# A change to a kernel

A Trainium2 kernel in Tile for eight cores. Each change is traced through the code before it is run; then its result is given, and at the end why.

## The inputs

From the reference program:

~~~python
kernel_name = 'mk_xattn_ffn_d1_seqx_r4_8e2e26'
~~~

The reference program's inputs, by name, type and shape, before any split over the cores:

~~~text
x: bfloat16 [4, 512, 256]
ctx_768: bfloat16 [4, 512, 192]
L0_xattn_Wq: bfloat16 [256, 256]
L0_xattn_bq: bfloat16 [256]
L0_xattn_Wk: bfloat16 [192, 256]
L0_xattn_bk: bfloat16 [256]
L0_xattn_Wv: bfloat16 [192, 256]
L0_xattn_bv: bfloat16 [256]
L0_ffn_Wr: bfloat16 [8, 256]
L0_ffn_W1: bfloat16 [8, 1024, 256]
L0_ffn_b1: bfloat16 [8, 1024]
L0_ffn_W2: bfloat16 [8, 256, 1024]
L0_ffn_b2: bfloat16 [8, 256]
~~~

## The kernel

This version passes the check below.

~~~python
import math
from contextlib import ExitStack
from concourse import mybir
from concourse.bass import MemoryType
from concourse.kernels.custom_comms.operand import get_peer_info
from concourse.libnrt import ArmIdentity
from concourse.masks import make_identity
BF = mybir.dt.bfloat16
F32 = mybir.dt.float32
U32 = mybir.dt.uint32
I32 = mybir.dt.int32
ACT = mybir.ActivationFunctionType
OP = mybir.AluOpType
AX = mybir.AxisListType
ENG = mybir.EngineType
C = 128
def input_shard_spec():
    return {
        "x": (("core_a", "core_b"), "hbm", None),
        "ctx_768": (("core_a", "core_b"), None, None),
    }
def kernel(tc, ins, outs):
    nc = tc.nc
    es = ExitStack()
    with es:
        es.enter_context(tc.manual_schedule(engines={ENG.PE, ENG.Activation, ENG.DVE, ENG.Pool, ENG.SP}))
        _body(tc, nc, ins, outs, es)
def _body(tc, nc, ins, outs, es):
    x, ctx = ins["x"], ins["ctx_768"]
    out = outs[0]
    cp = es.enter_context(tc.tile_pool(name="const", bufs=1))
    wp = es.enter_context(tc.tile_pool(name="work", bufs=3))
    pp = es.enter_context(tc.tile_pool(name="psum", bufs=1, space=MemoryType.PSUM))
    def ps(shape, dt, tag, bufs):
        return pp.tile(shape, dt, name=tag, tag=tag, bufs=bufs)
    def bank(tag, dt=F32):
        return ps([128, 512 if dt == F32 else 1024], dt, tag, 1)
    def tp():
        return bank("tp", BF)
    def mm():
        return ps([128, 512], F32, "mm", 3)
    V, S, P, T = nc.vector, nc.scalar, nc.gpsimd, nc.tensor
    ctx_sb = cp.tile([128, 4, 192], BF, name="ctx_sb")
    nc.sync.dma_start(out=ctx_sb[:], in_=ctx[0].rearrange("(p j) t -> p j t", j=4))
    x_sb = cp.tile([128, 2, 256], BF, name="x_sb")
    nc.sync.dma_start(out=x_sb[:], in_=x[0].rearrange("(p j) h -> p j h", j=2))
    wk = cp.tile([96, 2, 256], BF, name="wk")
    nc.sync.dma_start(out=wk[:], in_=ins["L0_xattn_Wk"][:, :].rearrange("(c p) h -> p c h", p=96))
    wq = cp.tile([128, 2, 256], BF, name="wq")
    nc.sync.dma_start(out=wq[:], in_=ins["L0_xattn_Wq"][:, :].rearrange("(c p) h -> p c h", p=128))
    wv = cp.tile([96, 2, 264], BF, name="wv")
    nc.sync.dma_start(out=wv[:, :, 0:256], in_=ins["L0_xattn_Wv"][:, :].rearrange("(c p) h -> p c h", p=96))
    rows = cp.tile([128, 776], BF, name="rows")
    bk, bq, bv = rows[:, 0:256], rows[:, 256:512], rows[:, 512:776]
    wr = cp.tile([8, 256], BF, name="wr")
    vb = cp.tile([64, 128], BF, name="vb")
    b2_sb = cp.tile([128, 256], BF, name="b2_sb")
    w1flat = ins["L0_ffn_W1"][:, :, :].rearrange("e m h -> (e m) h")
    w2flat = ins["L0_ffn_W2"][:, :, :].rearrange("e h m -> (e h) m")
    w1T, w2T = [None] * 8, [None] * 8
    for e0, n in ((0, 1), (1, 2), (3, 2), (5, 2), (7, 1)):
        a = cp.tile([128, 2, n * 1024], BF, name=f"w1T{e0}")
        nc.sync.dma_start_transpose(out=a[:], in_=w1flat[e0 * 1024:(e0 + n) * 1024])
        b = cp.tile([128, 8, n * 256], BF, name=f"w2T{e0}")
        nc.sync.dma_start_transpose(out=b[:], in_=w2flat[e0 * 256:(e0 + n) * 256])
        for i in range(n):
            w1T[e0 + i] = a[:, :, i * 1024:(i + 1) * 1024]
            w2T[e0 + i] = b[:, :, i * 256:(i + 1) * 256]
    S.preload_act_table_set("natural_log_exp_and_others")
    zc = cp.tile([128, 512], BF, name="zc")
    V.memset(zc[:], 0.0)
    V.memset(rows[:], 0.0)
    eps = cp.tile([128, 1], F32, name="eps")
    V.memset(eps[:], 1e-5)
    ln16 = cp.tile([128, 1], F32, name="ln16")
    V.memset(ln16[:], -math.log(16.0))
    zero1 = cp.tile([128, 1], F32, name="zero1")
    V.memset(zero1[:], 0.0)
    e0 = cp.tile([128, 1], BF, name="e0")
    V.memset(e0[:], 0.0)
    V.memset(e0[0:1], 1.0)
    one0 = cp.tile([128, 128], BF, name="one0")
    V.memset(one0[:], 0.0)
    V.memset(one0[0:1], 1.0)
    stdp = cp.tile([128, 2, 128], BF, name="stdp")
    V.memset(stdp[:], 0.0)
    Gb = cp.tile([128, 2, 128], BF, name="Gb")
    V.memset(Gb[:], 0.0)
    V.memset(b2_sb[:], 0.0)
    ident = cp.tile([128, 128], BF, name="ident")
    make_identity(nc, ident[:])
    P.dma_start(out=bk[0:1], in_=ins["L0_xattn_bk"][None, :])
    P.dma_start(out=bq[0:1], in_=ins["L0_xattn_bq"][None, :])
    cd = cp.tile([128, 2, 128], BF, name="cd")
    P.memset(cd[:], -1.0 / 256.0)
    P.affine_select(out=cd[:, 0], in_=cd[:, 0], compare_op=OP.not_equal, fill=255.0 / 256.0, base=0, pattern=[[-1, 128]], channel_multiplier=1)
    P.dma_start(out=wr[:], in_=ins["L0_ffn_Wr"][:, :])
    P.dma_start(out=bv[0:1, 0:256], in_=ins["L0_xattn_bv"][None, :])
    P.dma_start(out=vb[:], in_=ins["L0_ffn_b1"][:, :].rearrange("e (c p) -> (e c) p", p=128))
    P.dma_start(out=b2_sb[0:8], in_=ins["L0_ffn_b2"][:, :])
    u2 = cp.tile([128, 2, 128], BF, name="u2")
    iota8 = cp.tile([128, 8], F32, name="iota8")
    iodd = cp.tile([128, C], BF, name="iodd")
    P.iota(iota8[:], [[1, 8]], base=0, channel_multiplier=0, allow_small_or_imprecise_dtypes=True)
    P.iota(iodd[:], [[2, C]], base=1, channel_multiplier=0, allow_small_or_imprecise_dtypes=True)
    P.memset(u2[:], 2.0)
    P.affine_select(out=u2[:, 0], in_=u2[:, 0], compare_op=OP.is_ge, fill=0.0, base=0, pattern=[[1, 128]], channel_multiplier=-1)
    P.affine_select(out=u2[:, 0], in_=u2[:, 0], compare_op=OP.not_equal, fill=1.0, base=0, pattern=[[1, 128]], channel_multiplier=-1)
    onesq = cp.tile([128, 128], BF, name="onesq")
    P.memset(onesq[:], 1.0)
    hTs = [cp.tile([128, 8, C], BF, name=f"hT{i}") for i in range(3)]
    for i in range(3):
        P.memset(hTs[i][:], 0.0)
    every = [cp.tile([128, 8, 256], BF, name=f"every{j}") for j in range(2)]
    for j in range(2):
        P.memset(every[j][:], 0.0)
    def dummy(n, t, cols=512):
        for i in range(n):
            T.matmul(t[:, 0:cols], lhsT=zc[:, 0:128], rhs=zc[:, 0:cols], start=True, stop=True)
    dummy(5, mm())
    ctxT = cp.tile([96, 2, 512], BF, name="ctxT")
    for c in range(2):
        t = bank(("tp", "y")[c], BF)
        for j in range(4):
            T.transpose(out=t[0:96, j * 128:(j + 1) * 128], in_=ctx_sb[:, j, c * 96:(c + 1) * 96], identity=ident[:])
        S.copy(out=ctxT[:, c], in_=t[0:96, 0:512])
    xT = cp.tile([128, 2, 256], BF, name="xT")
    tx = bank("g", BF)
    for j in range(2):
        for ic in range(2):
            T.transpose(out=tx[:, ic * 256 + j * 128: ic * 256 + (j + 1) * 128], in_=x_sb[:, j, ic * 128:(ic + 1) * 128], identity=ident[:])
    st = cp.tile([128, 2, 6], F32, name="st")
    mv = cp.tile([128, 2, 2], F32, name="mv")
    lnv = cp.tile([128, 2], F32, name="lnv")
    rs16 = cp.tile([128, 2], F32, name="rs16")
    for j in range(2):
        V.bn_stats(out=st[:, j], in_=x_sb[:, j])
    for j in range(2):
        V.bn_aggr(out=mv[:, j], in_=st[:, j])
    S.activation(out=lnv[:], in_=mv[:, :, 1], func=ACT.Ln, bias=eps[:])
    S.activation(out=stdp[:, :, 0], in_=lnv[:], func=ACT.Exp, scale=0.5, bias=zero1[:])
    V.tensor_copy(out=xT[:].rearrange("p a b -> p (a b)"), in_=tx[:, 0:512])
    wqc = cp.tile([128, 2, 256], BF, name="wqc")
    for c in range(2):
        w_ps = mm()
        T.matmul(w_ps[:, 0:256], lhsT=cd[:, 0], rhs=wq[:, c], start=True, stop=False)
        T.matmul(w_ps[:, 0:256], lhsT=cd[:, 1], rhs=wq[:, 1 - c], start=False, stop=True)
        if c == 0:
            V.tensor_copy(out=wqc[:, c], in_=w_ps[:, 0:256])
        else:
            S.copy(out=wqc[:, c], in_=w_ps[:, 0:256])
    cak = cp.tile([128, 2], F32, name="cak")
    kb_ps = bank("o0")
    for c in range(2):
        T.matmul(kb_ps[:, c:c + 1], lhsT=bk[:, c * 128:(c + 1) * 128], rhs=e0[:], start=True, stop=True)
    V.tensor_copy(out=cak[:], in_=kb_ps[:, 0:2])
    kT = cp.tile([128, 2, 512], BF, name="kT")
    srow = cp.tile([128, 256], BF, name="srow")
    t = tp()
    for hc in range(2):
        k_ps = mm()
        for c in range(2):
            T.matmul(k_ps[:], lhsT=wk[:, c, hc * 128:(hc + 1) * 128], rhs=ctxT[:, c], start=c == 0, stop=c == 1)
        if hc == 0:
            for j in range(2):
                T.transpose(out=t[:, j * 128:(j + 1) * 128], in_=stdp[:, j], identity=ident[:])
            S.activation(out=kT[:, 0], in_=k_ps[:], func=ACT.Identity, bias=cak[:, 0:1])
            V.tensor_copy(out=srow[:], in_=t[:, 0:256])
        else:
            V.tensor_scalar(out=kT[:, 1], in0=k_ps[:], scalar1=cak[:, 1:2], scalar2=None, op0=OP.add)
    qT = cp.tile([128, 2, 256], BF, name="qT")
    for hc in range(2):
        q_ps = mm() if hc == 0 else bank("g")
        for ic in range(2):
            T.matmul(q_ps[:, 0:256], lhsT=wqc[:, ic, hc * 128:(hc + 1) * 128], rhs=xT[:, ic], start=ic == 0, stop=False)
        T.matmul(q_ps[:, 0:256], lhsT=bq[:, hc * 128:(hc + 1) * 128], rhs=srow[:], start=False, stop=True)
        if hc == 0:
            S.copy(out=qT[:, 0], in_=q_ps[:, 0:256])
        else:
            V.tensor_copy(out=qT[:, 1], in_=q_ps[:, 0:256])
    S.activation(out=rs16[:], in_=lnv[:], func=ACT.Exp, scale=-0.5, bias=ln16[:])
    nmax = cp.tile([128, 2], F32, name="nmax")
    nb = cp.tile([128, 2], F32, name="nb")
    ssum = cp.tile([128, 2], F32, name="ssum")
    rsum = cp.tile([128, 2], F32, name="rsum")
    wrT = cp.tile([128, 2, 8], BF, name="wrT")
    wvT = cp.tile([128, 2, 192], BF, name="wvT")
    cav = cp.tile([128, 2], F32, name="cav")
    bvb = cp.tile([128, 2, 128], BF, name="bvb")
    wrc = cp.tile([128, 2, 16], BF, name="wrc")
    cb = cp.tile([128, 64], F32, name="cb")
    sps, psb, pn = [], [], []
    for j in range(2):
        s_ps = mm()
        for hc in range(2):
            T.matmul(s_ps[:], lhsT=qT[:, hc, j * 128:(j + 1) * 128], rhs=kT[:, hc], start=hc == 0, stop=hc == 1)
        sps.append(s_ps)
    dmm = mm()
    twv = bank("y", BF)
    for hc in range(2):
        for c in range(2):
            T.transpose(out=twv[:, hc * 192 + c * 96:hc * 192 + (c + 1) * 96], in_=wv[:, c, hc * 128:(hc + 1) * 128], identity=ident[0:96, 0:96])
    for ic in range(2):
        T.transpose(out=twv[:, 384 + ic * 8:392 + ic * 8], in_=wr[:, ic * 128:(ic + 1) * 128], identity=ident[0:8, 0:8])
    g_ps = bank("g")
    for c in range(2):
        T.matmul(g_ps[:, 16 + c:17 + c], lhsT=bv[:, c * 128:(c + 1) * 128], rhs=e0[:], start=True, stop=True)
    tb = bank("tp", BF)
    T.transpose(out=tb[:, 0:64], in_=vb[:], identity=ident[0:64, 0:64])
    S.copy(out=wrT[:].rearrange("p a b -> p (a b)"), in_=twv[:, 384:400])
    S.copy(out=wvT[:].rearrange("p a b -> p (a b)"), in_=twv[:, 0:384])
    for j in range(2):
        V.tensor_reduce(out=nmax[:, j:j + 1], in_=sps[j][:], axis=AX.X, op=OP.max, negate=True)
        V.tensor_tensor(out=nb[:, j:j + 1], in0=nmax[:, j:j + 1], in1=rs16[:, j:j + 1], op=OP.mult)
        p_sb = cp.tile([128, 512], BF, name=f"p_sb{j}")
        S.activation(out=p_sb[:], in_=sps[j][:], func=ACT.Exp, scale=rs16[:, j:j + 1], bias=nb[:, j:j + 1], accum_out=ssum[:, j:j + 1])
        psb.append(p_sb)
        pn.append(cp.tile([128, 512], BF, name=f"pn{j}"))
    def normalize(j):
        V.reciprocal(out=rsum[:, j:j + 1], in_=ssum[:, j:j + 1])
        V.tensor_scalar(out=pn[j][:], in0=psb[j][:], scalar1=rsum[:, j:j + 1], scalar2=None, op0=OP.mult)
    os_ = []
    def o_pre(j):
        o_ps = bank(("o0", "o1")[j])
        T.matmul(o_ps[:, 0:264], lhsT=one0[:], rhs=bv, start=True, stop=False)
        T.matmul(o_ps[:, 0:256], lhsT=ident[:], rhs=x_sb[:, j], start=False, stop=False)
        os_.append(o_ps)
    def o_log(j):
        for k, lhs in enumerate((xT[:, 0, j * 128:(j + 1) * 128], xT[:, 1, j * 128:(j + 1) * 128], bvb[:, 0], bvb[:, 1])):
            for hl in range(2):
                T.matmul(os_[j][:, 256:264], lhsT=lhs, rhs=wrc[:, k % 2, hl * 8:hl * 8 + 8], start=False, stop=False)
    o_pre(0)
    for c in range(2):
        T.matmul(g_ps[:, c * 8:c * 8 + 8], lhsT=cd[:, 0], rhs=wrT[:, c], start=True, stop=False)
        T.matmul(g_ps[:, c * 8:c * 8 + 8], lhsT=cd[:, 1], rhs=wrT[:, 1 - c], start=False, stop=True)
    g3 = g_ps[:, 0:16].rearrange("p (a b) -> p a b", a=2)
    V.tensor_copy(out=wrc[:, :, 0:8], in_=g3)
    V.tensor_tensor(out=wrc[:, :, 8:16], in0=g3, in1=wrc[:, :, 0:8], op=OP.subtract)
    V.tensor_copy(out=cav[:], in_=g_ps[:, 16:18])
    for ic in range(2):
        P.tensor_copy(out=bvb[:, ic], in_=cav[:, ic:ic + 1].to_broadcast([128, 128]))
    S.copy(out=cb[:], in_=tb[:, 0:64])
    normalize(0)
    pT = cp.tile([128, 2, 512], BF, name="pT")
    aT = cp.tile([96, 2, 2, 128], BF, name="aT")
    st2 = cp.tile([128, 2, 6], F32, name="st2")
    mv2 = cp.tile([128, 2, 2], F32, name="mv2")
    rstd2 = cp.tile([128, 2], F32, name="rstd2")
    nmr = cp.tile([128, 2], F32, name="nmr")
    z = cp.tile([128, 2, 256], BF, name="z")
    v8 = cp.tile([128, 2, 8], F32, name="v8")
    i8 = cp.tile([128, 2, 8], U32, name="i8")
    eq = cp.tile([128, 2, 2, 8], BF, name="eq")
    dd = cp.tile([128, 2], F32, name="dd")
    th = cp.tile([128, 2], F32, name="th")
    g12 = cp.tile([128, 2, 2], F32, name="g12")
    ga = cp.tile([128, 2, 8], F32, name="ga")
    G = cp.tile([128, 2, 8], F32, name="G")
    asl = cp.tile([128, 2, 8], F32, name="asl")
    lnv2 = cp.tile([128, 2], F32, name="lnv2")
    def p_transposes(j):
        t = bank(("tp", "y")[j], BF)
        for kc in range(4):
            T.transpose(out=t[:, kc * 128:(kc + 1) * 128], in_=pn[j][:, kc * 128:(kc + 1) * 128], identity=ident[:])
        return t
    def a_mm(j):
        a_ps = mm()
        for c in range(2):
            for kc in range(4):
                T.matmul(a_ps[0:96, c * 128:(c + 1) * 128], lhsT=ctx_sb[:, kc, c * 96:(c + 1) * 96], rhs=pT[:, j, kc * 128:(kc + 1) * 128], start=kc == 0, stop=kc == 3)
        return a_ps
    def o_mm(j):
        for c in range(2):
            T.matmul(os_[j][:, 0:264], lhsT=aT[:, j, c], rhs=wv[:, c], start=False, stop=c == 1)
    o_pre(1)
    dummy(2, dmm)
    w_ps = bank("y")
    for c in range(2):
        for hc in range(2):
            T.matmul(w_ps[0:96, c * 8:c * 8 + 8], lhsT=wvT[:, hc, c * 96:(c + 1) * 96], rhs=wrc[:, hc, 0:8], start=hc == 0, stop=hc == 1)
    t0 = p_transposes(0)
    S.copy(out=pT[:, 0], in_=t0[:, 0:512])
    o_log(0)
    V.tensor_copy(out=wv[:, :, 256:264], in_=w_ps[0:96, 0:16].rearrange("p (a b) -> p a b", a=2))
    normalize(1)
    t1 = p_transposes(1)
    a0 = a_mm(0)
    V.tensor_copy(out=pT[:, 1], in_=t1[:, 0:512])
    S.copy(out=aT[:, 0].rearrange("p a b -> p (a b)"), in_=a0[0:96, 0:256])
    o_log(1)
    a1 = a_mm(1)
    o_mm(0)
    S.copy(out=aT[:, 1].rearrange("p a b -> p (a b)"), in_=a1[0:96, 0:256])
    o_mm(1)
    dummy(6, dmm)
    def rst(j):
        S.activation(out=lnv2[:, j:j + 1], in_=mv2[:, j, 1:2], func=ACT.Ln, bias=eps[:])
        S.activation(out=rstd2[:, j:j + 1], in_=lnv2[:, j:j + 1], func=ACT.Exp, scale=-0.5, bias=zero1[:])
    for j in range(2):
        V.bn_stats(out=st2[:, j], in_=os_[j][:, 0:256])
        V.max(out=v8[:, j], in_=os_[j][:, 256:264])
        V.bn_aggr(out=mv2[:, j], in_=st2[:, j])
        V.max_index(out=i8[:, j], in_max=v8[:, j], in_values=os_[j][:, 256:264])
        V.tensor_tensor(out=eq[:, j], in0=iota8[:, None, :].to_broadcast([128, 2, 8]), in1=i8[:, j, 0:2, None].to_broadcast([128, 2, 8]), op=OP.is_equal)
        rst(j)
    V.tensor_scalar(out=z[:, 0], in0=os_[0][:, 0:256], scalar1=mv2[:, 0, 0:1], scalar2=rstd2[:, 0:1], op0=OP.subtract, op1=OP.mult)
    V.scalar_tensor_tensor(out=nmr[:, 1:2], in0=mv2[:, 1, 0:1], scalar=-1.0, in1=rstd2[:, 1:2], op0=OP.mult, op1=OP.mult)
    S.activation(out=z[:, 1], in_=os_[1][:, 0:256], func=ACT.Identity, bias=nmr[:, 1:2], scale=rstd2[:, 1:2])
    S.preload_act_table_set("gelu_and_others")
    a_ps = mm()
    for j in range(2):
        for jj in range(j + 1):
            T.matmul(a_ps[:, j * 16:j * 16 + 16], lhsT=u2[:, int(jj < j)], rhs=eq[:, jj].rearrange("p a b -> p (a b)"), start=jj == 0, stop=jj == j)
    for j in range(2):
        T.matmul(a_ps[:, 32:48], lhsT=onesq[:], rhs=eq[:, j].rearrange("p a b -> p (a b)"), start=j == 0, stop=j == 1)
    V.tensor_reduce(out=asl[:], in_=a_ps[:, 0:32].rearrange("p (j k e) -> p j e k", j=2, k=2), axis=AX.X, op=OP.add)
    Ps, PGs = {}, {}
    def mk_p(e):
        p = wp.tile([128, 2, C], BF, name="P", bufs=3)
        for j in range(2):
            V.tensor_scalar(out=p[:, j], in0=iodd[:], scalar1=asl[:, j, e:e + 1], scalar2=None, op0=OP.is_equal)
        Ps[e] = p
    def mk_pg(e):
        p = wp.tile([128, 2, C], BF, name="PG", bufs=3)
        for j in range(2):
            P.tensor_scalar(out=p[:, j], in0=iodd[:], scalar1=asl[:, j, e:e + 1], scalar2=G[:, j, e:e + 1], op0=OP.is_equal, op1=OP.mult)
        PGs[e] = p
    mk_p(0)
    cnt = cp.tile([1, 8], F32, name="cnt")
    cnti = cp.tile([1, 8], I32, name="cnti")
    V.tensor_reduce(out=cnt[:], in_=a_ps[0:1, 32:48].rearrange("p (k e) -> p e k", k=2), axis=AX.X, op=OP.add)
    V.tensor_scalar(out=cnti[:], in0=cnt[:], scalar1=float(C), scalar2=1.0, op0=OP.min, op1=OP.max)
    mk_p(1)
    def shapes(eng):
        one = eng.alloc_register("one")
        eng.reg_mov(one, 1)
        regs = [eng.alloc_register(f"n{e}") for e in range(8)]
        eng.reg_load(regs, cnti[0:1, 0:8])
        sr = [eng.shape_register(e) for e in range(8)]
        for h in range(2):
            eng.move_shape(sr[h * 4:h * 4 + 4], [[(one, regs[h * 4 + i]), (one, one), (one, one), (one, one)] for i in range(4)])
        return sr
    def shaped(ap, sr, e):
        return ap if e == 0 else ap.shape_from_register(sr[e])
    zs, hs, ys, PTs = {}, {}, {}, {}
    gT = cp.tile([128, 256], BF, name="gT")
    x1 = cp.tile([128, 2, 256], F32, name="x1")
    def gather(e):
        g = gbank
        for hc in range(2):
            for j in range(2):
                T.matmul(shaped(g[:, hc * C:(hc + 1) * C], srT, e), lhsT=z[:, j, hc * 128:(hc + 1) * 128], rhs=shaped(Ps[e][:, j], srT, e), start=j == 0, stop=j == 1)
        zt = wp.tile([128, 2, C], BF, name="zt", bufs=2)
        V.tensor_copy(out=zt[:].rearrange("p a b -> p (a b)"), in_=g[:, 0:2 * C])
        zs[e] = zt
    def l1(e):
        hT = hTs[e % 3]
        for q in range(2):
            h_ps = mm()
            for m in range(4):
                mc = q * 4 + m
                for ic in range(2):
                    T.matmul(shaped(h_ps[:, m * C:(m + 1) * C], srT, e), lhsT=w1T[e][:, ic, mc * 128:(mc + 1) * 128], rhs=shaped(zs[e][:, ic], srT, e), start=ic == 0, stop=ic == 1)
            for m in range(4):
                mc = q * 4 + m
                S.activation(out=shaped(hT[:, mc], srS, e), in_=shaped(h_ps[:, m * C:(m + 1) * C], srS, e), func=ACT.Gelu, bias=cb[:, e * 8 + mc:e * 8 + mc + 1])
        hs[e] = hT
    def l2(e):
        y_ps = bank("y")
        for mc in range(8):
            T.matmul(y_ps[0:C, 0:256], lhsT=hs[e][:, mc], rhs=w2T[e][:, mc], start=mc == 0, stop=mc == 7)
        y = wp.tile([128, 256], BF, name="y", bufs=2)
        V.tensor_copy(out=y[0:C], in_=y_ps[0:C, 0:256])
        ys[e] = y
    def pt(e):
        t = tp()
        for j in range(2):
            T.transpose(out=t[0:C, j * 128:(j + 1) * 128], in_=PGs[e][:, j], identity=ident[:])
        p = wp.tile([128, 256], BF, name="PT", bufs=2)
        V.tensor_copy(out=p[0:C], in_=t[0:C, 0:256])
        PTs[e] = p
    def comb(e):
        for j in range(2):
            T.matmul(acc[j][:, 0:256], lhsT=PTs[e][0:C, j * 128:(j + 1) * 128], rhs=ys[e][0:C], start=e == 0, stop=e == 7)
    gbank = bank("g")
    srT = srS = None
    gather(0)
    V.tensor_tensor(out=dd[:], in0=v8[:, :, 0], in1=v8[:, :, 1], op=OP.subtract)
    V.scalar_tensor_tensor(out=dd[:], in0=dd[:], scalar=0.5, in1=rstd2[:], op0=OP.mult, op1=OP.mult)
    S.activation(out=th[:], in_=dd[:], func=ACT.Tanh)
    l1(0)
    srT = shapes(T)
    srS = shapes(S)
    for k in range(2):
        V.tensor_scalar(out=g12[:, :, k], in0=th[:], scalar1=0.5 - k, scalar2=0.5, op0=OP.mult, op1=OP.add)
    for k in range(2):
        V.tensor_tensor(out=(ga if k == 0 else G)[:], in0=eq[:, :, k], in1=g12[:, :, k:k + 1].to_broadcast([128, 2, 8]), op=OP.mult)
    V.tensor_tensor(out=G[:], in0=G[:], in1=ga[:], op=OP.add)
    V.tensor_copy(out=Gb[:, :, 0:8], in_=G[:])
    gather(1)
    mk_pg(0)
    for j in range(2):
        V.tensor_copy(out=x1[:, j], in_=os_[j][:, 0:256])
    mk_p(2)
    acc = [bank("o0"), bank("o1")]
    for e in range(1, 8):
        l1(e)
        if e + 1 < 8:
            gather(e + 1)
        if e + 2 < 8:
            mk_p(e + 2)
        mk_pg(e)
        pt(e - 1)
        l2(e - 1)
        if e == 3:
            t = tp()
            for j in range(2):
                T.transpose(out=t[:, j * 128:(j + 1) * 128], in_=Gb[:, j], identity=ident[:])
            V.tensor_copy(out=gT[:], in_=t[:, 0:256])
        if e == 4:
            for j in range(2):
                T.matmul(acc[j][:, 0:256], lhsT=gT[:, j * 128:(j + 1) * 128], rhs=b2_sb[:], start=False, stop=False)
        if e >= 2:
            comb(e - 2)
    pt(7)
    comb(6)
    y7 = wp.tile([128, 256], BF, name="y", bufs=2)
    for h in range(2):
        y_ps = bank("y") if h == 0 else gbank
        for mc in range(8):
            T.matmul(y_ps[0:C, 0:128], lhsT=hs[7][:, mc], rhs=w2T[7][:, mc, h * 128:(h + 1) * 128], start=mc == 0, stop=mc == 7)
        if h == 0:
            V.tensor_copy(out=y7[0:C, 0:128], in_=y_ps[0:C, 0:128])
        else:
            S.copy(out=y7[0:C, 128:256], in_=y_ps[0:C, 0:128])
    ys[7] = y7
    comb(7)
    ob = [cp.tile([128, 256], BF, name=f"ob{j}") for j in range(2)]
    for j in range(2):
        V.tensor_tensor(out=ob[j][:], in0=acc[j][:, 0:256], in1=x1[:, j], op=OP.add)
    pa_of = {ArmIdentity(k, n=128).logical: ArmIdentity(k, n=128).pa for k in range(128)}
    with tc.collective(replica_groups=[list(range(8))], shared_outs=[e[:] for e in every], sems=2) as cc:
        for arm in tc.SwitchCoreId([ENG.Pool], n=128):
            rank = arm.logical % 8
            root = pa_of[arm.logical - rank]
            if rank == 0:
                cc.wait_entry_barrier(synchronizes=[e[:] for e in every])
                total = sum(get_peer_info(pa_of[arm.logical + r], root).peer_dma_mask.bit_count() for r in range(1, 8))
                for j in range(2):
                    cc.wait_inc(cc.sems[j], total, acquire=[every[j][:]])
            else:
                peer = get_peer_info(arm.pa, root)
                for j in range(2):
                    cc.remote_dma(every[j][:, rank], ob[j][:], remote_sem=cc.sems[j], pid=peer.peer_pid, routing_id=peer.peer_routing_id, dma_engine_mask=peer.peer_dma_mask)
    o = out[:, :, :].rearrange("b s h -> (b s h)").rearrange("(r p j f) -> p r j f", r=8, p=128, j=2)
    for j in range(2):
        nc.scalar.dma_start(out=o[:, 0:1, j], in_=ob[j][:, None, :])
        nc.sync.dma_start(out=o[:, 1:8, j], in_=every[j][:, 1:8])
~~~

## The check

Each version is built for the chip and then run in the instruction-level simulator with its race detector on. The run must end, and the outputs must be finite and agree with the reference within bounds. A version can fail by a data race, a semaphore race, a deadlock, NaN or inf, wrong values, a read of memory that it has not written, or a refusal by the build. The simulator fills memory that was never written with NaN and refuses most reads of bytes that still belong to an earlier tile. Tile gives a tile its slot at its first write; tiles of one tag take their slots in the order in which the code first writes them, while other ready work may be reordered; a deadlock over slots is found when the kernel is built.

## Change 1, to the kernel above

~~~diff
--- before.py
+++ after.py
@@ -49,7 +49,6 @@
     wq = cp.tile([128, 2, 256], BF, name="wq")
     nc.sync.dma_start(out=wq[:], in_=ins["L0_xattn_Wq"][:, :].rearrange("(c p) h -> p c h", p=128))
     wv = cp.tile([96, 2, 264], BF, name="wv")
-    nc.sync.dma_start(out=wv[:, :, 0:256], in_=ins["L0_xattn_Wv"][:, :].rearrange("(c p) h -> p c h", p=96))
     rows = cp.tile([128, 776], BF, name="rows")
     bk, bq, bv = rows[:, 0:256], rows[:, 256:512], rows[:, 512:776]
     wr = cp.tile([8, 256], BF, name="wr")
@@ -58,24 +57,21 @@
     w1flat = ins["L0_ffn_W1"][:, :, :].rearrange("e m h -> (e m) h")
     w2flat = ins["L0_ffn_W2"][:, :, :].rearrange("e h m -> (e h) m")
     w1T, w2T = [None] * 8, [None] * 8
-    for e0, n in ((0, 1), (1, 2), (3, 2), (5, 2), (7, 1)):
-        a = cp.tile([128, 2, n * 1024], BF, name=f"w1T{e0}")
-        nc.sync.dma_start_transpose(out=a[:], in_=w1flat[e0 * 1024:(e0 + n) * 1024])
-        b = cp.tile([128, 8, n * 256], BF, name=f"w2T{e0}")
-        nc.sync.dma_start_transpose(out=b[:], in_=w2flat[e0 * 256:(e0 + n) * 256])
-        for i in range(n):
-            w1T[e0 + i] = a[:, :, i * 1024:(i + 1) * 1024]
-            w2T[e0 + i] = b[:, :, i * 256:(i + 1) * 256]
+    for which, e0, n in ((1, 0, 3), (2, 0, 3), (1, 3, 3), (2, 3, 3), (1, 6, 2), (2, 6, 1), (2, 7, 1)):
+        if which == 1:
+            a = cp.tile([128, 2, n * 1024], BF, name=f"w1T{e0}")
+            nc.sync.dma_start_transpose(out=a[:], in_=w1flat[e0 * 1024:(e0 + n) * 1024])
+            for i in range(n):
+                w1T[e0 + i] = a[:, :, i * 1024:(i + 1) * 1024]
+        else:
+            b = cp.tile([128, 8, n * 256], BF, name=f"w2T{e0}")
+            nc.sync.dma_start_transpose(out=b[:], in_=w2flat[e0 * 256:(e0 + n) * 256])
+            for i in range(n):
+                w2T[e0 + i] = b[:, :, i * 256:(i + 1) * 256]
     S.preload_act_table_set("natural_log_exp_and_others")
     zc = cp.tile([128, 512], BF, name="zc")
     V.memset(zc[:], 0.0)
     V.memset(rows[:], 0.0)
-    eps = cp.tile([128, 1], F32, name="eps")
-    V.memset(eps[:], 1e-5)
-    ln16 = cp.tile([128, 1], F32, name="ln16")
-    V.memset(ln16[:], -math.log(16.0))
-    zero1 = cp.tile([128, 1], F32, name="zero1")
-    V.memset(zero1[:], 0.0)
     e0 = cp.tile([128, 1], BF, name="e0")
     V.memset(e0[:], 0.0)
     V.memset(e0[0:1], 1.0)
@@ -94,6 +90,32 @@
     cd = cp.tile([128, 2, 128], BF, name="cd")
     P.memset(cd[:], -1.0 / 256.0)
     P.affine_select(out=cd[:, 0], in_=cd[:, 0], compare_op=OP.not_equal, fill=255.0 / 256.0, base=0, pattern=[[-1, 128]], channel_multiplier=1)
+    P.dma_start(out=wv[:, :, 0:256], in_=ins["L0_xattn_Wv"][:, :].rearrange("(c p) h -> p c h", p=96))
+    def dummy(n, t, cols=512):
+        for i in range(n):
+            T.matmul(t[:, 0:cols], lhsT=zc[:, 0:128], rhs=zc[:, 0:cols], start=True, stop=True)
+    dummy(5, mm())
+    ctxT = cp.tile([96, 2, 512], BF, name="ctxT")
+    for c in range(2):
+        t = bank(("tp", "y")[c], BF)
+        for j in range(4):
+            T.transpose(out=t[0:96, j * 128:(j + 1) * 128], in_=ctx_sb[:, j, c * 96:(c + 1) * 96], identity=ident[:])
+        S.copy(out=ctxT[:, c], in_=t[0:96, 0:512])
+    xT = cp.tile([128, 2, 256], BF, name="xT")
+    tx = bank("g", BF)
+    for j in range(2):
+        for ic in range(2):
+            T.transpose(out=tx[:, ic * 256 + j * 128: ic * 256 + (j + 1) * 128], in_=x_sb[:, j, ic * 128:(ic + 1) * 128], identity=ident[:])
+    st = cp.tile([128, 2, 6], F32, name="st")
+    mv = cp.tile([128, 2, 2], F32, name="mv")
+    rs16 = cp.tile([128, 2], F32, name="rs16")
+    for j in range(2):
+        V.bn_stats(out=st[:, j], in_=x_sb[:, j])
+    for j in range(2):
+        V.bn_aggr(out=mv[:, j], in_=st[:, j])
+    P.tensor_scalar(out=stdp[:, :, 0], in0=mv[:, :, 1], scalar1=1e-5, scalar2=0.5, op0=OP.add, op1=OP.pow)
+    P.tensor_scalar(out=rs16[:], in0=mv[:, :, 1], scalar1=1e-5, scalar2=-0.5, op0=OP.add, op1=OP.pow)
+    P.tensor_scalar(out=rs16[:], in0=rs16[:], scalar1=1.0 / 16.0, scalar2=None, op0=OP.mult)
     P.dma_start(out=wr[:], in_=ins["L0_ffn_Wr"][:, :])
     P.dma_start(out=bv[0:1, 0:256], in_=ins["L0_xattn_bv"][None, :])
     P.dma_start(out=vb[:], in_=ins["L0_ffn_b1"][:, :].rearrange("e (c p) -> (e c) p", p=128))
@@ -109,36 +131,9 @@
     onesq = cp.tile([128, 128], BF, name="onesq")
     P.memset(onesq[:], 1.0)
     hTs = [cp.tile([128, 8, C], BF, name=f"hT{i}") for i in range(3)]
-    for i in range(3):
-        P.memset(hTs[i][:], 0.0)
     every = [cp.tile([128, 8, 256], BF, name=f"every{j}") for j in range(2)]
     for j in range(2):
         P.memset(every[j][:], 0.0)
-    def dummy(n, t, cols=512):
-        for i in range(n):
-            T.matmul(t[:, 0:cols], lhsT=zc[:, 0:128], rhs=zc[:, 0:cols], start=True, stop=True)
-    dummy(5, mm())
-    ctxT = cp.tile([96, 2, 512], BF, name="ctxT")
-    for c in range(2):
-        t = bank(("tp", "y")[c], BF)
-        for j in range(4):
-            T.transpose(out=t[0:96, j * 128:(j + 1) * 128], in_=ctx_sb[:, j, c * 96:(c + 1) * 96], identity=ident[:])
-        S.copy(out=ctxT[:, c], in_=t[0:96, 0:512])
-    xT = cp.tile([128, 2, 256], BF, name="xT")
-    tx = bank("g", BF)
-    for j in range(2):
-        for ic in range(2):
-            T.transpose(out=tx[:, ic * 256 + j * 128: ic * 256 + (j + 1) * 128], in_=x_sb[:, j, ic * 128:(ic + 1) * 128], identity=ident[:])
-    st = cp.tile([128, 2, 6], F32, name="st")
-    mv = cp.tile([128, 2, 2], F32, name="mv")
-    lnv = cp.tile([128, 2], F32, name="lnv")
-    rs16 = cp.tile([128, 2], F32, name="rs16")
-    for j in range(2):
-        V.bn_stats(out=st[:, j], in_=x_sb[:, j])
-    for j in range(2):
-        V.bn_aggr(out=mv[:, j], in_=st[:, j])
-    S.activation(out=lnv[:], in_=mv[:, :, 1], func=ACT.Ln, bias=eps[:])
-    S.activation(out=stdp[:, :, 0], in_=lnv[:], func=ACT.Exp, scale=0.5, bias=zero1[:])
     V.tensor_copy(out=xT[:].rearrange("p a b -> p (a b)"), in_=tx[:, 0:512])
     wqc = cp.tile([128, 2, 256], BF, name="wqc")
     for c in range(2):
@@ -174,11 +169,7 @@
         for ic in range(2):
             T.matmul(q_ps[:, 0:256], lhsT=wqc[:, ic, hc * 128:(hc + 1) * 128], rhs=xT[:, ic], start=ic == 0, stop=False)
         T.matmul(q_ps[:, 0:256], lhsT=bq[:, hc * 128:(hc + 1) * 128], rhs=srow[:], start=False, stop=True)
-        if hc == 0:
-            S.copy(out=qT[:, 0], in_=q_ps[:, 0:256])
-        else:
-            V.tensor_copy(out=qT[:, 1], in_=q_ps[:, 0:256])
-    S.activation(out=rs16[:], in_=lnv[:], func=ACT.Exp, scale=-0.5, bias=ln16[:])
+        S.copy(out=qT[:, hc], in_=q_ps[:, 0:256])
     nmax = cp.tile([128, 2], F32, name="nmax")
     nb = cp.tile([128, 2], F32, name="nb")
     ssum = cp.tile([128, 2], F32, name="ssum")
@@ -205,8 +196,6 @@
     g_ps = bank("g")
     for c in range(2):
         T.matmul(g_ps[:, 16 + c:17 + c], lhsT=bv[:, c * 128:(c + 1) * 128], rhs=e0[:], start=True, stop=True)
-    tb = bank("tp", BF)
-    T.transpose(out=tb[:, 0:64], in_=vb[:], identity=ident[0:64, 0:64])
     S.copy(out=wrT[:].rearrange("p a b -> p (a b)"), in_=twv[:, 384:400])
     S.copy(out=wvT[:].rearrange("p a b -> p (a b)"), in_=twv[:, 0:384])
     for j in range(2):
@@ -239,7 +228,9 @@
     V.tensor_copy(out=cav[:], in_=g_ps[:, 16:18])
     for ic in range(2):
         P.tensor_copy(out=bvb[:, ic], in_=cav[:, ic:ic + 1].to_broadcast([128, 128]))
-    S.copy(out=cb[:], in_=tb[:, 0:64])
+    for i in range(3):
+        P.memset(hTs[i][:], 0.0)
+    S.preload_act_table_set("gelu_and_others")
     normalize(0)
     pT = cp.tile([128, 2, 512], BF, name="pT")
     aT = cp.tile([96, 2, 2, 128], BF, name="aT")
@@ -257,7 +248,6 @@
     ga = cp.tile([128, 2, 8], F32, name="ga")
     G = cp.tile([128, 2, 8], F32, name="G")
     asl = cp.tile([128, 2, 8], F32, name="asl")
-    lnv2 = cp.tile([128, 2], F32, name="lnv2")
     def p_transposes(j):
         t = bank(("tp", "y")[j], BF)
         for kc in range(4):
@@ -278,11 +268,14 @@
     for c in range(2):
         for hc in range(2):
             T.matmul(w_ps[0:96, c * 8:c * 8 + 8], lhsT=wvT[:, hc, c * 96:(c + 1) * 96], rhs=wrc[:, hc, 0:8], start=hc == 0, stop=hc == 1)
+    tb = bank("g", BF)
+    T.transpose(out=tb[:, 0:64], in_=vb[:], identity=ident[0:64, 0:64])
+    S.copy(out=cb[:], in_=tb[:, 0:64])
     t0 = p_transposes(0)
-    S.copy(out=pT[:, 0], in_=t0[:, 0:512])
     o_log(0)
     V.tensor_copy(out=wv[:, :, 256:264], in_=w_ps[0:96, 0:16].rearrange("p (a b) -> p a b", a=2))
     normalize(1)
+    V.tensor_copy(out=pT[:, 0], in_=t0[:, 0:512])
     t1 = p_transposes(1)
     a0 = a_mm(0)
     V.tensor_copy(out=pT[:, 1], in_=t1[:, 0:512])
@@ -293,20 +286,21 @@
     S.copy(out=aT[:, 1].rearrange("p a b -> p (a b)"), in_=a1[0:96, 0:256])
     o_mm(1)
     dummy(6, dmm)
-    def rst(j):
-        S.activation(out=lnv2[:, j:j + 1], in_=mv2[:, j, 1:2], func=ACT.Ln, bias=eps[:])
-        S.activation(out=rstd2[:, j:j + 1], in_=lnv2[:, j:j + 1], func=ACT.Exp, scale=-0.5, bias=zero1[:])
+    x1 = cp.tile([128, 2, 256], F32, name="x1")
     for j in range(2):
         V.bn_stats(out=st2[:, j], in_=os_[j][:, 0:256])
         V.max(out=v8[:, j], in_=os_[j][:, 256:264])
         V.bn_aggr(out=mv2[:, j], in_=st2[:, j])
         V.max_index(out=i8[:, j], in_max=v8[:, j], in_values=os_[j][:, 256:264])
-        V.tensor_tensor(out=eq[:, j], in0=iota8[:, None, :].to_broadcast([128, 2, 8]), in1=i8[:, j, 0:2, None].to_broadcast([128, 2, 8]), op=OP.is_equal)
-        rst(j)
-    V.tensor_scalar(out=z[:, 0], in0=os_[0][:, 0:256], scalar1=mv2[:, 0, 0:1], scalar2=rstd2[:, 0:1], op0=OP.subtract, op1=OP.mult)
-    V.scalar_tensor_tensor(out=nmr[:, 1:2], in0=mv2[:, 1, 0:1], scalar=-1.0, in1=rstd2[:, 1:2], op0=OP.mult, op1=OP.mult)
-    S.activation(out=z[:, 1], in_=os_[1][:, 0:256], func=ACT.Identity, bias=nmr[:, 1:2], scale=rstd2[:, 1:2])
-    S.preload_act_table_set("gelu_and_others")
+        if j == 1:
+            V.tensor_tensor(out=eq[:, j], in0=iota8[:, None, :].to_broadcast([128, 2, 8]), in1=i8[:, j, 0:2, None].to_broadcast([128, 2, 8]), op=OP.is_equal)
+        P.tensor_scalar(out=rstd2[:, j:j + 1], in0=mv2[:, j, 1:2], scalar1=1e-5, scalar2=-0.5, op0=OP.add, op1=OP.pow)
+        P.tensor_scalar(out=nmr[:, j:j + 1], in0=mv2[:, j, 0:1], scalar1=rstd2[:, j:j + 1], scalar2=-1.0, op0=OP.mult, op1=OP.mult)
+        S.activation(out=z[:, j], in_=os_[j][:, 0:256], func=ACT.Identity, bias=nmr[:, j:j + 1], scale=rstd2[:, j:j + 1])
+        if j == 0:
+            V.tensor_tensor(out=eq[:, j], in0=iota8[:, None, :].to_broadcast([128, 2, 8]), in1=i8[:, j, 0:2, None].to_broadcast([128, 2, 8]), op=OP.is_equal)
+    for j in range(2):
+        S.copy(out=x1[:, j], in_=os_[j][:, 0:256])
     a_ps = mm()
     for j in range(2):
         for jj in range(j + 1):
@@ -330,7 +324,6 @@
     cnti = cp.tile([1, 8], I32, name="cnti")
     V.tensor_reduce(out=cnt[:], in_=a_ps[0:1, 32:48].rearrange("p (k e) -> p e k", k=2), axis=AX.X, op=OP.add)
     V.tensor_scalar(out=cnti[:], in0=cnt[:], scalar1=float(C), scalar2=1.0, op0=OP.min, op1=OP.max)
-    mk_p(1)
     def shapes(eng):
         one = eng.alloc_register("one")
         eng.reg_mov(one, 1)
@@ -341,10 +334,9 @@
             eng.move_shape(sr[h * 4:h * 4 + 4], [[(one, regs[h * 4 + i]), (one, one), (one, one), (one, one)] for i in range(4)])
         return sr
     def shaped(ap, sr, e):
-        return ap if e == 0 else ap.shape_from_register(sr[e])
+        return ap if sr is None else ap.shape_from_register(sr[e])
     zs, hs, ys, PTs = {}, {}, {}, {}
     gT = cp.tile([128, 256], BF, name="gT")
-    x1 = cp.tile([128, 2, 256], F32, name="x1")
     def gather(e):
         g = gbank
         for hc in range(2):
@@ -385,12 +377,13 @@
     gbank = bank("g")
     srT = srS = None
     gather(0)
+    mk_p(1)
+    srT = shapes(T)
     V.tensor_tensor(out=dd[:], in0=v8[:, :, 0], in1=v8[:, :, 1], op=OP.subtract)
     V.scalar_tensor_tensor(out=dd[:], in0=dd[:], scalar=0.5, in1=rstd2[:], op0=OP.mult, op1=OP.mult)
     S.activation(out=th[:], in_=dd[:], func=ACT.Tanh)
+    srS = shapes(S)
     l1(0)
-    srT = shapes(T)
-    srS = shapes(S)
     for k in range(2):
         V.tensor_scalar(out=g12[:, :, k], in0=th[:], scalar1=0.5 - k, scalar2=0.5, op0=OP.mult, op1=OP.add)
     for k in range(2):
@@ -399,8 +392,6 @@
     V.tensor_copy(out=Gb[:, :, 0:8], in_=G[:])
     gather(1)
     mk_pg(0)
-    for j in range(2):
-        V.tensor_copy(out=x1[:, j], in_=os_[j][:, 0:256])
     mk_p(2)
     acc = [bank("o0"), bank("o1")]
     for e in range(1, 8):
@@ -425,21 +416,20 @@
     pt(7)
     comb(6)
     y7 = wp.tile([128, 256], BF, name="y", bufs=2)
+    y_ps = [bank("y"), gbank]
     for h in range(2):
-        y_ps = bank("y") if h == 0 else gbank
         for mc in range(8):
-            T.matmul(y_ps[0:C, 0:128], lhsT=hs[7][:, mc], rhs=w2T[7][:, mc, h * 128:(h + 1) * 128], start=mc == 0, stop=mc == 7)
-        if h == 0:
-            V.tensor_copy(out=y7[0:C, 0:128], in_=y_ps[0:C, 0:128])
-        else:
-            S.copy(out=y7[0:C, 128:256], in_=y_ps[0:C, 0:128])
-    ys[7] = y7
-    comb(7)
+            T.matmul(y_ps[h][0:C, 0:128], lhsT=hs[7][:, mc], rhs=w2T[7][:, mc, h * 128:(h + 1) * 128], start=mc == 0, stop=mc == 7)
+    V.tensor_copy(out=y7[0:C, 0:128], in_=y_ps[0][0:C, 0:128])
+    S.copy(out=y7[0:C, 128:256], in_=y_ps[1][0:C, 0:128])
+    for h in range(2):
+        for j in range(2):
+            T.matmul(acc[j][:, h * 128:(h + 1) * 128], lhsT=PTs[7][0:C, j * 128:(j + 1) * 128], rhs=y7[0:C, h * 128:(h + 1) * 128], start=False, stop=h == 1)
     ob = [cp.tile([128, 256], BF, name=f"ob{j}") for j in range(2)]
     for j in range(2):
         V.tensor_tensor(out=ob[j][:], in0=acc[j][:, 0:256], in1=x1[:, j], op=OP.add)
     pa_of = {ArmIdentity(k, n=128).logical: ArmIdentity(k, n=128).pa for k in range(128)}
-    with tc.collective(replica_groups=[list(range(8))], shared_outs=[e[:] for e in every], sems=2) as cc:
+    with tc.collective(replica_groups=[list(range(8))], shared_outs=[e[:] for e in every], sems=4) as cc:
         for arm in tc.SwitchCoreId([ENG.Pool], n=128):
             rank = arm.logical % 8
             root = pa_of[arm.logical - rank]
@@ -447,12 +437,15 @@
                 cc.wait_entry_barrier(synchronizes=[e[:] for e in every])
                 total = sum(get_peer_info(pa_of[arm.logical + r], root).peer_dma_mask.bit_count() for r in range(1, 8))
                 for j in range(2):
-                    cc.wait_inc(cc.sems[j], total, acquire=[every[j][:]])
+                    for h in range(2):
+                        cc.wait_inc(cc.sems[2 * j + h], total, acquire=[every[j][h * 64:h * 64 + 64]])
             else:
                 peer = get_peer_info(arm.pa, root)
                 for j in range(2):
-                    cc.remote_dma(every[j][:, rank], ob[j][:], remote_sem=cc.sems[j], pid=peer.peer_pid, routing_id=peer.peer_routing_id, dma_engine_mask=peer.peer_dma_mask)
+                    for h in range(2):
+                        cc.remote_dma(every[j][h * 64:h * 64 + 64, rank], ob[j][h * 64:h * 64 + 64], remote_sem=cc.sems[2 * j + h], pid=peer.peer_pid, routing_id=peer.peer_routing_id, dma_engine_mask=peer.peer_dma_mask)
     o = out[:, :, :].rearrange("b s h -> (b s h)").rearrange("(r p j f) -> p r j f", r=8, p=128, j=2)
     for j in range(2):
         nc.scalar.dma_start(out=o[:, 0:1, j], in_=ob[j][:, None, :])
-        nc.sync.dma_start(out=o[:, 1:8, j], in_=every[j][:, 1:8])
+        for h in range(2):
+            nc.sync.dma_start(out=o[h * 64:h * 64 + 64, 1:8, j], in_=every[j][h * 64:h * 64 + 64, 1:8])
~~~

### Trace

1. Hunks in order.
 - Wv load leaves SP and is issued from Pool after `cd`.
 - Expert weights are transposed in seven DMAs instead of ten.
 - `eps`, `ln16`, `zero1`, `lnv`, `lnv2` are removed.
 - The early transposes and the statistics move up. `stdp` and `rs16` come from Pool `pow`.
 - `hTs` memsets move after `bvb`.
 - Both `qT` halves are copied by ScalarE.
 - `tb` moves from tag `tp` to tag `g`, after `w_ps`. The gelu preload moves up.
 - `pT[:, 0]` is copied by VectorE after `normalize(1)`.
 - `rstd2`, `nmr` come from Pool, both `z` halves and `x1` from ScalarE.
 - `mk_p(1)` follows `gather(0)`; `shaped` tests `sr is None`; both `shapes` calls precede `l1(0)`.
 - The last combine is split by column half. The collective has four semaphores over 64-partition halves, and the root's stores are split too.

2. Weight tiles. The triples with which = 1 cover experts 0-2, 3-5 and 6-7. Those with which = 2 cover 0-2, 3-5, 6 and 7. For (1,0,3), `a` is [128,2,3072] from rows 0:3072 of width 256. For (2,3,3), `b` is [128,8,768] from rows 768:1536. For (2,7,1), rows are 1792:2048. Names w1T0/3/6 and w2T0/3/6/7 are distinct, and every list entry is filled. Total bytes are unchanged: 8·1024·2 elements for W1 and 8·256·8 for W2 per partition. All transposes remain on one SP stream, so the two-stream corruption warning does not arise. Row counts are multiples of 16 and the dtype is two bytes.

3. Wv. Are its bytes present before the first read? The first readers are the `twv` transposes on `wv[:, c, hc*128:...]`, columns 0:256, and the Pool DMA is traced before them. Columns 256:264 are written by `V.tensor_copy(out=wv[:, :, 256:264]...)` ahead of `o_mm(0)`. The source fed a BF tile through SP before, where a cast is not possible, so this is a plain copy from Pool.

4. Removed constants. `eps` served the two Ln calls, `ln16` the old `rs16`, `zero1` the Exp calls with scale ±0.5. All those calls are deleted. The remaining activations use `cak`, `nb`, `nmr`, `cb` or no bias. No dangling name remains.

5. Statistics. `stdp` becomes (var+1e-5)^0.5; the old value was exp(0.5·ln(var+eps)), the same. `rs16` becomes (var+1e-5)^-0.5 and then times 1/16; the old one was exp(-0.5·lnv - ln 16), the same. Operands are SBUF [128,2] views, so Pool touches no PSUM. The base is positive. The Trainium skill does not say whether Pool has `pow`; no printed line speaks against it. The rest of `stdp` is still zero from V.memset, which is traced first. The second `rs16` instruction reads the first on the same partitions.

6. Early queue waits. Pool waits for `mv`, VectorE makes `mv` from `x_sb` (an SP DMA), and neither needs later Pool work. TensorE transposes `stdp` after Pool's `pow`. No cycle forms here.

7. Tag `g`, one slot. Order: `tx`, `q_ps` (hc=1), `g_ps`, `tb`, `gbank`. Could `tb` reach the slot while `g_ps` is live? The last reads of `g_ps` are the two `wrc` operations and `cav`, all traced before `tb`. TensorE at `tb` waits for `cav`. VectorE reaches `cav` after both `tensor_reduce` and `nb` steps, needing scores, `rs16` and `wrT`, and ScalarE copies `wrT` before its Exps. ScalarE's `cb` copy waits only for `tb`. `gbank` is first written in `gather(0)`, after `cb`. The chain moves forward only.

8. Tags `tp` and `y`. `tp` goes from the srow tile to `t0`, no `tb` between. `y` goes `twv`, `w_ps`, `t1`. VectorE order is wv copy, `normalize(1)`, `pT[:,0]`, `pT[:,1]`. TensorE order is `w_ps`, `tb`, `t0`, o_log(0), `t1`, `a0`. `t1` needs `pn[1]` and the freed `y`, both available before `pT[:,0]`; `a0` needs `pT[:,0]`, whose inputs `t0` precede it. `o_log(0)` needs `bvb`, which Pool writes before the hTs memsets. These waits resolve.

9. Activation tables. Before the moved preload lie both `p_sb` Exps. After it come copies, Identity, Tanh and Gelu, with no Exp or Ln. Identity and copy are filler functions of every set per the Trainium skill (ScalarE: Activation LUTs). Tanh already ran behind the gelu preload.

10. Second normalization. `nmr` = mean·rstd·(-1), and z = rstd·x + nmr, for both j. ScalarE reads `os_[j]` while VectorE also reads that bank. The accesses are to one PSUM tile, and Tile orders two engines in one bank, so `max_index` on bank o0 and `z[:,0]` do not overlap. `x1` reads the final `os_` sums before `acc` takes o0/o1. The first `comb(0)` with start=True waits for the release that includes the `x1` reads.

11. Expert 0 under registers. `gather(0)` runs with `srT = None` and writes all 256 columns of `gbank`. This matters because `gather(1)` writes only n1 columns in each half while `V.tensor_copy` reads `g[:, 0:2 * C]`; the leftovers are finite and written. Then `srT` and `srS` are set, so `l1(0)` computes n0 columns. Activation reads the same n0 columns of `h_ps`. `l2(0)` reads all 128 columns of `hTs[0]`: does anyone write n0..127? `P.memset(hTs[i][:], 0.0)` does, traced earlier. For e=3 the same buffer holds leftovers of expert 0, finite, and PT rows beyond the count are zero. For e=7 `hTs[1]` holds e=1 and e=4 remains, likewise. Both `shapes` calls need `cnti`, written by VectorE before `gather(0)`; counts lie in 1..128.

12. Buffers of P. P0, P1, P2 fill three slots; `mk_p(3)` at e=1 reuses P0's, whose reader `gather(0)` is long past. `mk_p(1)` precedes `gather(1)`. For mm, s0, s1 and `dmm` hold the three slots, with `a0`, `a1`, `a_ps` following in that order; this is untouched.

13. Last combine. TensorE fills `y_ps[0]` and `y_ps[1]` (banks y and g; the last read of g was gather(7)'s copy at e=6). The copies fill y7 0:128 and 128:256. The products go to acc columns 0:128 with stop=False and 128:256 with stop=True. Do columns 0:128 lack a close? The skill's PSUM page measures that `last_mm` has no effect on hardware, and bits are set from comb(0), so both halves add. `ob` reads after all four. `comb(7)` is not called, so `ys[7]` is not needed.

14. Collective. Semaphore 2j+h takes 0,1,2,3. Each peer sends one DMA per semaphore, seven peers in all, and the root waits for `total`, the sum of mask popcounts. The increment counts engines rather than bytes: the skill's DMA page has all SWDGE engines post whatever the shape, and 64 rows still divide by 16. Each acquire names the half its DMA fills: `every[j][h*64:h*64+64]`. The stores read exactly those halves, slots 1:8, so every byte has an acquire. Distinct semaphores mean no mixed counts. The entry barrier covers whole tiles after their memsets. Non-root cores read their zeroed `every`, never written remotely.

15. Weighing. No certain fault was found. Small residual doubts are Pool `pow`, the larger transposes, and the stop flag. The riskiest new access is `l2(0)` reading columns of `hTs[0]` that the register-shaped Gelu skips, closed by the moved `P.memset(hTs[i][:], 0.0)`, with the full unshaped `gather(0)` doing the same for `gbank`. The forecast is a pass.

Verdict before the run: it passes the check (chance of passing: 85 in 100).

### Result

The version was refused by the build.

~~~text
AssertionError: tensor_scalar on nc.gpsimd: op0=add and op1=pow must each be one of bypass, add, subtract, mult, max, min, is_equal, is_gt, is_ge, is_le, is_lt, the Pool engine's TENSOR_SCALAR op set (neuron-cc: NCC_IXCG966 "Instruction engine check failed (Pool)"; a bit-vector op pair is a Vector-engine-only form there, NCC_IBIR766). not_equal and the bit-vector ops run on nc.vector.tensor_scalar; divide, pow, mod and abs_max on neither engine's tensor_scalar
~~~

## Trying a fix

The message names a `tensor_scalar` on `nc.gpsimd` with `op0=add` and `op1=pow`; `pow` is outside the Pool set and refused on VectorE's `tensor_scalar` too. Building runs the code in order, so the first such line is the one for `stdp[:, :, 0]`. The lines for `rs16` and `rstd2[:, j:j + 1]` make the same slip. Changing the issuing engine therefore cures none of them. A repair has to supply var+1e-5 to the powers 0.5 and -0.5 through supported operations. ScalarE's Ln and Exp did this before the change, with `eps`, `zero1`, `ln16`, `lnv` and `lnv2`. The early gelu preload relied on `pow` replacing the later Ln and Exp, so it must now follow `rstd2`. The Pool `nmr` uses only `mult` and stays.

~~~diff
--- before.py
+++ after.py
@@ -73,4 +73,10 @@
     V.memset(zc[:], 0.0)
     V.memset(rows[:], 0.0)
+    eps = cp.tile([128, 1], F32, name="eps")
+    V.memset(eps[:], 1e-5)
+    ln16 = cp.tile([128, 1], F32, name="ln16")
+    V.memset(ln16[:], -math.log(16.0))
+    zero1 = cp.tile([128, 1], F32, name="zero1")
+    V.memset(zero1[:], 0.0)
     e0 = cp.tile([128, 1], BF, name="e0")
     V.memset(e0[:], 0.0)
@@ -109,4 +115,5 @@
     st = cp.tile([128, 2, 6], F32, name="st")
     mv = cp.tile([128, 2, 2], F32, name="mv")
+    lnv = cp.tile([128, 2], F32, name="lnv")
     rs16 = cp.tile([128, 2], F32, name="rs16")
     for j in range(2):
@@ -114,7 +121,7 @@
     for j in range(2):
         V.bn_aggr(out=mv[:, j], in_=st[:, j])
-    P.tensor_scalar(out=stdp[:, :, 0], in0=mv[:, :, 1], scalar1=1e-5, scalar2=0.5, op0=OP.add, op1=OP.pow)
-    P.tensor_scalar(out=rs16[:], in0=mv[:, :, 1], scalar1=1e-5, scalar2=-0.5, op0=OP.add, op1=OP.pow)
-    P.tensor_scalar(out=rs16[:], in0=rs16[:], scalar1=1.0 / 16.0, scalar2=None, op0=OP.mult)
+    S.activation(out=lnv[:], in_=mv[:, :, 1], func=ACT.Ln, bias=eps[:])
+    S.activation(out=stdp[:, :, 0], in_=lnv[:], func=ACT.Exp, scale=0.5, bias=zero1[:])
+    S.activation(out=rs16[:], in_=lnv[:], func=ACT.Exp, scale=-0.5, bias=ln16[:])
     P.dma_start(out=wr[:], in_=ins["L0_ffn_Wr"][:, :])
     P.dma_start(out=bv[0:1, 0:256], in_=ins["L0_xattn_bv"][None, :])
@@ -231,5 +238,4 @@
     for i in range(3):
         P.memset(hTs[i][:], 0.0)
-    S.preload_act_table_set("gelu_and_others")
     normalize(0)
     pT = cp.tile([128, 2, 512], BF, name="pT")
@@ -249,4 +255,5 @@
     G = cp.tile([128, 2, 8], F32, name="G")
     asl = cp.tile([128, 2, 8], F32, name="asl")
+    lnv2 = cp.tile([128, 2], F32, name="lnv2")
     def p_transposes(j):
         t = bank(("tp", "y")[j], BF)
@@ -295,5 +302,6 @@
         if j == 1:
             V.tensor_tensor(out=eq[:, j], in0=iota8[:, None, :].to_broadcast([128, 2, 8]), in1=i8[:, j, 0:2, None].to_broadcast([128, 2, 8]), op=OP.is_equal)
-        P.tensor_scalar(out=rstd2[:, j:j + 1], in0=mv2[:, j, 1:2], scalar1=1e-5, scalar2=-0.5, op0=OP.add, op1=OP.pow)
+        S.activation(out=lnv2[:, j:j + 1], in_=mv2[:, j, 1:2], func=ACT.Ln, bias=eps[:])
+        S.activation(out=rstd2[:, j:j + 1], in_=lnv2[:, j:j + 1], func=ACT.Exp, scale=-0.5, bias=zero1[:])
         P.tensor_scalar(out=nmr[:, j:j + 1], in0=mv2[:, j, 0:1], scalar1=rstd2[:, j:j + 1], scalar2=-1.0, op0=OP.mult, op1=OP.mult)
         S.activation(out=z[:, j], in_=os_[j][:, 0:256], func=ACT.Identity, bias=nmr[:, j:j + 1], scale=rstd2[:, j:j + 1])
@@ -302,4 +310,5 @@
     for j in range(2):
         S.copy(out=x1[:, j], in_=os_[j][:, 0:256])
+    S.preload_act_table_set("gelu_and_others")
     a_ps = mm()
     for j in range(2):
~~~

No `pow` remains, and the restored formulas are those of the passing kernel. ScalarE waits for `mv`, which VectorE makes from `x_sb`, and later for Pool's `nmr`, which needs only `rstd2` and `mv2`; neither wait closes a cycle. The added tiles hold a few bytes per partition. The refusal ended the build early, so faults in the larger transposes, the half-partition remote DMAs or the final matmul's stop flags may still show. A pass is more likely than not. Chance of passing: 73 in 100.

The patched version passed the check.

The pass confirms that nothing the patched version keeps from the change is refused or fails the check; the patched version was not run on a chip. The patch cures the fault for the check. It gives up the powers on Pool and the early gelu preload, while `nmr` stays there. The text before the patch says the preload "must now follow `rstd2`". No run shows that: the skill has the compiler back end place a load before every activation that needs one. The late preload is the kernel's earlier order, and the early one was not tried with `Ln` and `Exp` behind it.

## Why change 1 failed

The builder accepts a `tensor_scalar` on an engine only if both ops are in that engine's set. The rule comes from the message, which rules the power out on either engine's form. Change 1 puts `op1=OP.pow` on three Pool lines, for `stdp`, `rs16` and `rstd2`. Before the change the same values came from ScalarE's `Ln` and `Exp`, and the kernel's one Pool `tensor_scalar`, in `mk_pg`, used only is_equal and mult.

On a chip. The build refuses this version, so no program exists and nothing reaches a chip.

The trace in hindsight. Step 5 went wrong. It reached the right lines, asked whether Pool has `pow`, and closed on "no printed line speaks against it". The absence of an objection is not support. Step 15 kept `pow` as a small residual doubt and still forecast a pass at 85. That the passing kernel obtained the same powers through `Ln` and `Exp` on ScalarE was a warning in the printed code, though no proof.

Step 5 settled values and memory but left the op's legality open, and step 10 took `rstd2` as given without testing its op pair on Pool. Step 9 found no Exp or Ln behind the moved preload; that held only while `pow` stood in for them, so the preload's new place depended on the open question. Step 3's reading of the Wv load as a plain copy holds. Step 14 applies SWDGE counting to the remote sends without showing that it holds for them; it has no bearing on this refusal, and the patched version keeps those lines.

To carry over. When a change moves arithmetic to Pool `tensor_scalar`, check each of `op0` and `op1` against the op set in the message; `pow` is on neither engine's `tensor_scalar`, and an op that nothing printed confirms is an open risk, not a closed step.
